# A change to a kernel

A Trainium2 kernel in raw Bass. Each change is traced through the code before it is run; then its result is given, and at the end why.

## The inputs

From the reference program:

~~~python
kernel_name = 'mk_seq_postln_d2_jaxref_r8_15b184'
~~~

The reference program's inputs, by name, type and shape:

~~~text
L0_attn_x: float32 [4, 1024, 128]
L0_attn_Wqkv: float32 [384, 128]
L0_attn_Wout: float32 [128, 128]
L0_ffn_Wg: float32 [8, 128]
L0_ffn_W1: float32 [8, 256, 128]
L0_ffn_W2: float32 [8, 256, 128]
L0_ffn_W3: float32 [8, 128, 256]
L1_attn_w_qkv: float32 [384, 128]
L1_attn_w_out: float32 [128, 128]
L1_attn_b_out: float32 [128]
L1_ffn_rW1: float32 [128, 256]
L1_ffn_rb1: float32 [256]
L1_ffn_rW2: float32 [256, 4]
L1_ffn_rb2: float32 [4]
L1_ffn_We1: float32 [4, 128, 512]
L1_ffn_be1: float32 [4, 512]
L1_ffn_We2: float32 [4, 512, 128]
L1_ffn_be2: float32 [4, 128]
~~~

## The kernel

This version passes the check below. Parts that the changes do not touch are left out, as marked.

~~~python
from contextlib import ExitStack
import numpy as np
import concourse.bass as bass
from concourse import mybir
ALU = mybir.AluOpType
ACT = mybir.ActivationFunctionType
AXX = mybir.AxisListType.X
F32 = mybir.dt.float32
F32R = mybir.dt.float32r
U32 = mybir.dt.uint32
P = 128
B, T, D, H = 4, 1024, 128, 16
DK = D // H
NTOK = B * T
CH = 512
TPC = CH // P
CPB = T // CH
KT = T // P
NT = NTOK // P
HG = 4
G = H // HG
NG = B * G
SLOT = 32
E0, F0 = 8, 256
E1, F1 = 4, 512
NH = E0 * F0 // P
# ... lines 27 to 30 left out
NS = 2
NP = 4
AHEAD = 3
VW = P + SLOT
# ... lines 35 to 38 left out
        for kt in range(KT if not causal else (qc + 1) * TPC):
# ... lines 40 to 44 left out
class Layer:
    def __init__(self, n, sem):
        self.n = n
# ... lines 48 to 67 stand in the diff
        self.v_staged = sem(f"l{n}_v_staged")
        self.scores_ready = sem(f"l{n}_scores_ready")
        self.exp_done = sem(f"l{n}_exp_done")
        self.act_hi = sem(f"l{n}_act_hi")
        self.dve_hi = sem(f"l{n}_dve_hi")
        self.dve_lo = sem(f"l{n}_dve_lo")
        self.pool_lo = sem(f"l{n}_pool_lo")
# ... lines 75 to 78 left out
        self.spare_free = sem(f"l{n}_spare_free")
        self.chain = sem(f"l{n}_chain")
        self.normed = sem(f"l{n}_normed")
# ... lines 82 to 100 stand in the diff
        if s < 0:
            return (i - 1, s + self.S) if prev else None
        if s >= self.S:
            return (i + 1, s - self.S) if nxt else None
        return i, s
class Chain:
    def __init__(self, eng, sem):
        self.eng, self.sem, self.base, self.n = eng, sem, 0, 0
    def at(self, base):
        self.base, self.n = base, 0
    def link(self, ins, apart=None):
        self.n += 1
        ins.then_inc(self.sem, 1)
        self.eng.wait_ge(self.sem, self.base + self.n)
        if apart is not None:
            self.eng.sem_inc(apart, 1)
def build_program(nc, d, out):
    with ExitStack() as ctx:
        def sb(name, shape, dt=F32):
            return ctx.enter_context(nc.sbuf_tensor(name, shape, dt))
        def sem(name):
            return ctx.enter_context(nc.semaphore(name))
        bank = [ctx.enter_context(nc.psum_tensor(f"bank{i}", [P, CH], F32)) for i in range(4)]
        score = [ctx.enter_context(nc.psum_tensor(f"score{i}", [P, 2, CH], F32)) for i in range(NS)]
        hbank = [score[0][:, 0, :], score[0][:, 1, :], score[1][:, 0, :], score[1][:, 1, :]]
        ident = sb("ident", [P, P])
        tri = sb("tri", [P, P])
        expert_row = sb("expert_row", [2 * E0, E0, P], F32R)
        iota8 = sb("iota8", [P, E0])
        w_qkv0 = sb("w_qkv0", [P, 3, P])
        w_qkv1 = sb("w_qkv1", [P, 5, P])
        w_o = [sb(f"w_o{n}", [P, D]) for n in range(2)]
        b_o1 = sb("b_o1", [P, D])
# ... lines 134 to 138 left out
        rb2 = sb("rb2", [P, E1])
        be1 = sb("be1", [P, NH])
        be2 = sb("be2", [2 * E0, D])
        x_tm = sb("x_tm", [P, NT, D])
        v_all = sb("v_all", [P, NT, D])
# ... lines 144 to 158 left out
        with ExitStack() as overlay:
            def osb(name, shape, dt=F32):
                return overlay.enter_context(nc.sbuf_tensor(name, shape, dt))
            k_st = [osb(f"k_st{p}", [P, HG, T], F32R) for p in range(2)]
            q_st = [osb(f"q_st{p}", [P, T], F32R) for p in range(2)]
            v_st = osb("v_st", v_st_shape, F32R)
            probs = [osb(f"probs{p}", [P, 2, CH]) for p in range(NP)]
            p_hi = [osb(f"p_hi{p}", [P, 2, CH], F32R) for p in range(NP)]
            p_lo = [osb(f"p_lo{p}", [P, 2, CH], F32R) for p in range(NP)]
            o_sb = osb("o_sb", [P, CH])
            o_lo = osb("o_lo", [P, TPC, HG, DK])
            o_sum = osb("o_sum", [P, TPC, HG, DK])
            o_rcp = osb("o_rcp", [P, TPC, HG])
            negmax_h = osb("negmax_h", [P, KT, HG, 2])
# ... lines 173 to 178 stand in the diff
            xt = [osb(f"xt{i}", [P, CH]) for i in range(2)]
            xt2 = xt[1]
            x_hi = [osb(f"x_hi{i}", [P, CH], F32R) for i in range(2)]
# ... lines 182 to 207 stand in the diff
        we2_loaded = sem("we2_loaded")
        rows_ready = sem("rows_ready")
        w_upper = sem("w_upper")
        w_lower = sem("w_lower")
# ... lines 212 to 220 stand in the diff
                self.x_turned = sem(f"st{n}_x_turned")
                self.xt_ready = sem(f"st{n}_xt_ready")
                self.qkv_ready = sem(f"st{n}_qkv_ready")
                self.halves_hi = sem(f"st{n}_halves_hi")
                self.halves_lo = sem(f"st{n}_halves_lo")
                self.v_saved = sem(f"st{n}_v_saved")
# ... lines 227 to 233 stand in the diff
                self.o_turned = sem(f"st{n}_o_turned")
                self.ot_ready = sem(f"st{n}_ot_ready")
# ... lines 236 to 269 left out
                    self.xt2_ready = sem("st1_xt2_ready")
                else:
# ... lines 272 to 283 stand in the diff
            return i // G, i % G
        def o_bank(L, qc):
            return bank[qc] if L.causal else bank[0]
        def pe_max_job(pe, L, i, p, m):
            qt, j, half = m // (HG * 2), m // 2 % HG, m % 2
            pe.wait_ge(L.smax_free, i * L.max_jobs + m + 1)
            nc.tensor.matmul(bank[1 + m % 2][:, :], q_st[p][:, qt * P:(qt + 1) * P],
# ... lines 291 to 298 stand in the diff
                                           negmax2[:, half * TPC + t, :], ident[:, :])
            last.then_inc(L.spare_ready, 1)
        def pe_norm(pe, L, chunk, job):
            pe.wait_ge(L.o_saved, chunk + 1)
            pe.wait_ge(L.spare_free, job + 1)
            for t in range(TPC):
                last = nc.tensor.transpose(bank[3][:, t * P:(t + 1) * P], o_sb[:, t * P:(t + 1) * P], ident[:, :])
            last.then_inc(L.spare_ready, 1)
        def pe_scores(pe, L, i, p, s):
            qc, kt, hp, q0, w, _ = L.steps[s]
            pe.wait_ge(L.exp_done, i * L.S + s + 1)
            for a in range(2):
                j = 2 * hp + a
# ... lines 312 to 370 stand in the diff
            with pe.Fori(0, NG // 2 - 1) as u:
# ... lines 372 to 378 stand in the diff
            act.wait_ge(L.pv_done, i * L.S + s + 1)
            nc.scalar.activation(probs[s % NP][:, :, 0:w], score[s % NS][:, :, 0:w], ACT.Exp,
                                 scale=SCALE).then_inc(L.exp_done, 1)
        def wait_probs(eng, L, i, s):
            if L.causal:
                eng.wait_ge(L.clip_done, i * L.S + s + 1)
            else:
                eng.wait_ge(L.exp_done, NS + i * L.S + s + 1)
        def act_hi(act, L, i, s):
            if L.hi_on[s] != "act":
                return
            w = L.steps[s][4]
# ... lines 391 to 402 stand in the diff
                    act_exp(act, L, *ahead)
# ... lines 404 to 418 stand in the diff
                    act_hi(act, L, 0, s)
            act_round(act, L, 0, 0, False, True)
            with act.Fori(0, NG // 2 - 1) as u:
# ... lines 422 to 425 left out
        def dve_clip(dve, L, i, s):
            qc, kt, hp, q0, w, _ = L.steps[s]
# ... lines 428 to 431 left out
            if q0 == kt * P:
                dve_chain[0].link(ins)
                ins = nc.vector.tensor_tensor(e[:, :, 0:P], e[:, :, 0:P],
# ... lines 435 to 450 left out
        def dve_norm(dve, L, job, tile, g):
            c = dve_chain[0]
            turned = bank[3][:, :].rearrange("p (t j c) -> p t j c", t=TPC, j=HG)
            dve.wait_ge(L.spare_ready, job + 1)
            nc.vector.reciprocal(o_rcp[:, :, :], turned[:, :, :, DK])
            c.link(nc.vector.tensor_copy(o_lo[:, :, :, :], turned[:, :, :, LO:LO + DK]))
            c.link(nc.vector.tensor_tensor(o_sum[:, :, :, :], turned[:, :, :, 0:DK], o_lo[:, :, :, :], ALU.add))
            dve.sem_inc(L.spare_free, 1)
            dst = o_tm[:, bass.ds(tile, TPC), bass.ds(g * HG * DK, HG * DK)].rearrange("p t (j c) -> p t j c", c=DK)
            nc.vector.tensor_tensor(dst, o_sum[:, :, :, :],
                                    o_rcp[:, :, :, None].broadcast_to([P, TPC, HG, DK]),
                                    ALU.mult).then_inc(L.normed, 1)
        def dve_max_job(dve, L, i, m):
            qt, j, half = m // (HG * 2), m // 2 % HG, m % 2
# ... lines 465 to 486 stand in the diff
                    nc.vector.tensor_copy(o_sb[:, :], o_bank(L, qc)[:, :]).then_inc(L.o_saved, 1)
                    dve.wait_ge(L.o_saved, CPB * i + qc + 1)
                    dve.sem_inc(L.o_free, 1)
                ahead = L.around(i, s + AHEAD, prev, nxt)
                if ahead:
# ... lines 492 to 516 stand in the diff
                dve_hi(dve, L, 0, s)
                if s < AHEAD - 1:
                    lower_half(dve, nc.vector, L, 0, s, "dve", L.dve_lo)
            dve_round(dve, L, 0, False, True)
            total = c.n
            per = links(L, True, True)
            with dve.Fori(0, NG // 2 - 1) as u:
                for k in range(2):
                    c.at(total + (2 * u + k) * per)
                    dve_round(dve, L, 2 * u + 1 + k, True, True)
                    assert c.n == per
# ... lines 528 to 534 stand in the diff
                "p t (j c) -> p (t j) c", c=DK)
            dst = v_st[:, kt, :].rearrange("p (j c) -> p j c", c=VW)
            nc.gpsimd.tensor_copy(dst[:, :, 0:DK], src).then_inc(v_upper, 1)
            pool.wait_ge(v_upper, L.n * NG * KT + KT * i + kt + 1)
            pool.sem_inc(apart_pool, 1)
            nc.gpsimd.tensor_tensor(dst[:, :, LO:LO + DK], src, dst[:, :, 0:DK].bitcast(F32),
                                    ALU.subtract).then_inc(L.v_staged, 1)
        def pool_round(pool, L, i, prev, nxt):
            for s in range(L.S):
                ahead = L.around(i, s + AHEAD - 1, prev, nxt)
                if ahead:
                    lower_half(pool, nc.gpsimd, L, *ahead, "pool", L.pool_lo)
                if nxt:
                    for kt in range(KT):
                        if L.v_used[kt] == s - 1 or (s == L.S - 1 and L.v_used[kt] == s):
# ... lines 550 to 555 stand in the diff
            pool.wait_ge(fills, FILLS + 2 * L.n + 1)
            nc.gpsimd.memset(v_st[:, :, :].bitcast(F32).rearrange("p t (j c) -> p t j c", c=VW)[:, :, :, DK:DK + 1],
                             1.0).then_inc(fills, 1)
            pool.wait_ge(fills, FILLS + 2 * L.n + 2)
# ... lines 560 to 567 left out
            pool_round(pool, L, NG - 1, True, False)
# ... lines 569 to 622 stand in the diff
        for pl, steps in ((plan[0], (1, 2, 3, 4, 5, 6, 7, 8, 10, 11, None, 12, 13, 14)),
# ... lines 624 to 626 left out
        SPC = NH
        n_exp = [E0, E1]
        def wait_used(eng, signal, count):
# ... lines 630 to 633 left out
        def pe_hidden(pe, st, c, par, n, layer):
# ... lines 635 to 639 left out
            for k in range(2 if layer == 0 else 1):
                for a, (w, x) in enumerate(((w_hi[k], x_hi[par]), (w_lo[k], x_hi[par]), (w_hi[k], x_lo[par]))):
                    last = nc.tensor.matmul(hbank[2 * k + n % 2], w[:, slice_of(n)], x[:, :], start=(a == 0),
# ... lines 643 to 1003 left out
        def pool_end(pool, st, layer):
# ... lines 1005 to 1011 left out
            for c in (2 * B - 2, 2 * B - 1):
                pc.at(2 + 2 * (2 * B - 2) + c - (2 * B - 2))
# ... lines 1014 to 1043 stand in the diff
                sp.dma_start(w_raw[k][:, :], d[name]).then_inc(raw_loaded[k], 16)
            sp.dma_start(rope_a[:, :], d["rope_a"]).then_inc(w_loaded, 16)
            sp.dma_start(rope_b[:, :], d["rope_b"]).then_inc(w_loaded, 16)
            st = stages[1]
            with sp.Fori(0, B) as b:
# ... lines 1049 to 1055 stand in the diff
            sp_attention(sp, layers[1])
            sp.wait_ge(layers[1].normed, CPB * NG)
            sp.dma_start(w_raw[0][:, :], d["we1"]).then_inc(raw_loaded[0], 16)
            sp.dma_start(we2[:, :, :], d["we2"]).then_inc(we2_loaded, 16)
            st = stages[2]
            with sp.Fori(0, 2 * B) as c:
                sp.wait_ge(st.norm2, c + 1)
                sp.dma_start(out_tiles[:, bass.ds(c * TPC, TPC), :], x_out[:, :, :]).then_inc(st.stored, 16)
                sp.wait_ge(st.stored, 16 * (c + 1))
# ... lines 1065 to 1074 stand in the diff
            pool_attention(pool, layers[1])
# ... lines 1076 to 1091 stand in the diff
            act.wait_ge(stages[1].done, 2 * B + 1)
            act_attention(act, layers[1])
            act_end(act, stages[2], 1)
        @block.vector
        def _(dve):
            for L in layers:
                dve.sem_inc(L.exp_done, NS)
                dve.sem_inc(L.pv_done, NP)
                dve.sem_inc(L.o_free, 2 if L.causal else 1)
                dve.sem_inc(L.spare_free, 1)
            dve.sem_inc(layers[1].smax_free, NS)
            for st in stages[1:]:
                dve.sem_inc(st.s_done, NS)
                dve.sem_inc(st.gbc_saved, 1)
# ... lines 1106 to 1127 stand in the diff
            dve_end(dve, stages[1], 0)
            dve.wait_ge(stages[1].done, 2 * B + 1)
            dve_attention(dve, layers[1])
            dve.wait_ge(layers[1].normed, CPB * NG)
# ... lines 1132 to 1147 stand in the diff
            pe.wait_ge(stages[1].done, 2 * B + 1)
            pe_attention(pe, layers[1])
            pe_end(pe, stages[2], 1)
_IN_NAMES = ["x", "ident", "tri", "expert_row", "iota8", "w_qkv0", "w_qkv1", "w_o0", "w_o1", "rope_a",
             "rope_b", "b_o1", "wg", "w1", "w2", "w3", "rw1", "rb1", "rw2", "rb2", "we1", "be1", "we2", "be2"]
def _layout(i):
# ... lines 1154 to 1162 left out
    o["iota8"] = np.tile(np.arange(E0, dtype=f), (P, 1))
# ... lines 1164 to 1172 left out
    o["rope_a"] = c(np.tile(np.concatenate([cos, sin]), (H, 1)))
    o["rope_b"] = c(np.tile(np.concatenate([-sin, cos]), (H, 1)))
# ... lines 1175 to 1201 left out
~~~

## The check

Each version is built for the chip and then run in the instruction-level simulator with its race detector on. The run must end, and the outputs must be finite and agree with the reference within bounds. A version can fail by a data race, a semaphore race, a deadlock, NaN or inf, wrong values, a read of memory that it has not written, or a refusal by the build. The simulator fills memory that was never written with NaN and refuses most reads of bytes that still belong to an earlier tile.

## Change 1, to the kernel above

~~~diff
--- before.py
+++ after.py
@@ -48,20 +48,24 @@
         self.causal = n == 0
         self.steps = steps_of(self.causal)
         self.S = len(self.steps)
+        self.loads = 4 * HG if self.causal else 2 * HG + 2
         assert self.S % NP == 0 and self.S % NS == 0
         self.last = [s for s, x in enumerate(self.steps) if x[5]]
         if self.causal:
-            self.hi_on = ["act"] * self.S
+            self.hi_on = ["dve" if s % 6 == 2 else "act" for s in range(self.S)]
             self.lo_on = ["pool" if s % 2 else "dve" for s in range(self.S)]
         else:
-            self.hi_on = ["dve" if s > 25 and s % 2 else "act" for s in range(self.S)]
-            self.lo_on = ["pool" if s <= 25 and s % 4 else "dve" for s in range(self.S)]
+            self.hi_on = ["act"] * self.S
+            self.lo_on = ["pool" if s % 4 else "dve" for s in range(self.S)]
+        self.whole = [s for s in range(self.S) if s % 4 == 0] if self.causal else []
+        for s in self.whole:
+            self.hi_on[s] = self.lo_on[s] = None
         self.norm_prev, self.norm_0 = 2, self.last[0] + 3
-        self.max_from = 1
-        self.turn = [] if self.causal else [24, 25]
-        self.jobs0 = 1 + len(self.turn)
-        self.jobs = 2 + len(self.turn)
         self.max_jobs = 0 if self.causal else KT * HG * 2
+        self.max_step = 10
+        self.turn_here = None if self.causal else 11
+        self.turn_next = None if self.causal else 27
+        self.jobs = 2 if self.causal else 4
         self.v_used = [max(s for s, x in enumerate(self.steps) if x[1] == kt) for kt in range(KT)]
         self.stacks_loaded = [sem(f"l{n}_stacks_loaded{p}") for p in range(2)]
         self.zeroed = sem(f"l{n}_zeroed")
@@ -82,19 +86,25 @@
         if self.causal:
             self.clip_done = sem(f"l{n}_clip_done")
         else:
-            self.aug_loaded = [sem(f"l{n}_aug_loaded{p}") for p in range(2)]
+            self.aug_loaded = [[sem(f"l{n}_aug_loaded{p}{h}") for h in range(CPB)] for p in range(2)]
             self.smax_ready = sem(f"l{n}_smax_ready")
             self.smax_free = sem(f"l{n}_smax_free")
             self.negmax_ready = sem(f"l{n}_negmax_ready")
-    def spare_base(self, i):
-        return self.jobs0 + len(self.turn) + self.jobs * (i - 1)
-    def max_jobs_at(self, s):
-        if self.causal or s < self.max_from:
-            return range(0)
-        k = s - self.max_from
-        per = self.turn[0] - self.max_from
-        return range(min(self.max_jobs * k // per, self.max_jobs),
-                     min(self.max_jobs * (k + 1) // per, self.max_jobs))
+    def job_norm_prev(self, i):
+        return self.jobs * i - (1 if self.causal else 0)
+    def job_turn_here(self, i):
+        return self.jobs * i + 1
+    def job_norm_0(self, i):
+        return self.jobs * i + (0 if self.causal else 2)
+    def job_turn_next(self, i):
+        return self.jobs * i + 3
+    def max_jobs_at(self, s, nxt):
+        if self.causal:
+            return []
+        first = 2 * (s - self.max_step)
+        if first < 0:
+            return [(0, first + k + 2 * self.S) for k in range(2)]
+        return [(1, first + k) for k in range(2)] if nxt else []
     def count(self, on, who, i, s):
         return i * on.count(who) + on[:s + 1].count(who)
     def around(self, i, s, prev, nxt):
@@ -173,6 +183,8 @@
             negmax = osb("negmax", [P, KT, HG])
             negmax2 = osb("negmax2", [P, KT, 2 * HG])
             negmax_t = osb("negmax_t", [2 * HG, T], F32R)
+            ones_t = osb("ones_t", [HG, T])
+            zeros_t = osb("zeros_t", [HG, T])
         with ExitStack() as overlay:
             xs = [osb(f"xs{i}", [P, TPC, D]) for i in range(2)]
             x_out = osb("x_out", [P, TPC, D])
@@ -182,26 +194,28 @@
             x_lo = [osb(f"x_lo{i}", [P, CH], F32R) for i in range(2)]
             os_ = osb("os_", [P, TPC, D])
             ot = osb("ot", [P, CH])
-            rope_a = osb("rope_a", [P, T])
-            rope_b = osb("rope_b", [P, T])
             gate_bc = [osb(f"gate_bc{i}", [P, CH]) for i in range(2)]
             act_s = [osb(f"act_s{i}", [P, CH]) for i in range(2)]
             lin_u = [osb(f"lin_u{i}", [P, CH]) for i in range(2)]
             hid = [osb(f"hid{i}", [P, CH]) for i in range(2)]
             y_sb = osb("y_sb", [P, CH])
             res = [osb(f"res{i}", [P, TPC, D]) for i in range(2)]
-            rot = [osb(f"rot{i}", [P, CH]) for i in range(4)]
-            qk_hi = [osb(f"qk_hi{i}", [P, CH]) for i in range(2)]
-            qk_lo = [osb(f"qk_lo{i}", [P, CH]) for i in range(2)]
-            rh = osb("rh", [P, 2, CH])
+            qk_hi = [osb(f"qk_hi{i}", [P, CH]) for i in range(4)]
+            qk_lo = [osb(f"qk_lo{i}", [P, CH]) for i in range(4)]
             expert_raw = osb("expert_raw", [2 * E0, E0, P])
             gate_t = osb("gate_t", [2 * E0, CH], F32R)
             w_raw = [osb(f"w_raw{k}", [P, NH * P]) for k in range(2)]
             w_hi = [osb(f"w_hi{k}", [P, NH * P], F32R) for k in range(2)]
             w_lo = [osb(f"w_lo{k}", [P, NH * P], F32R) for k in range(2)]
-            we2 = osb("we2", [P, NH, P])
-        q_scr = [nc.dram_tensor(f"q_scr{n}", [B, 4, P, T], F32, kind="Internal").ap() for n in range(2)]
-        k_scr = [nc.dram_tensor(f"k_scr{n}", [B, 4, P, T], F32, kind="Internal").ap() for n in range(2)]
+            with ExitStack() as layer_only:
+                rope_a = layer_only.enter_context(nc.sbuf_tensor("rope_a", [P, T], F32))
+                rope_b = layer_only.enter_context(nc.sbuf_tensor("rope_b", [P, T], F32))
+                rot = [layer_only.enter_context(nc.sbuf_tensor(f"rot{i}", [P, CH], F32)) for i in range(4)]
+            with ExitStack() as layer_only:
+                rh = layer_only.enter_context(nc.sbuf_tensor("rh", [P, 2, CH], F32))
+                we2 = layer_only.enter_context(nc.sbuf_tensor("we2", [P, NH, P], F32))
+        q_scr = [nc.dram_tensor(f"q_scr{n}", [B, 2 + n, P, T], F32, kind="Internal").ap() for n in range(2)]
+        k_scr = [nc.dram_tensor(f"k_scr{n}", [B, 2 + n, P, T], F32, kind="Internal").ap() for n in range(2)]
         const_loaded = sem("const_loaded")
         w_loaded = sem("w_loaded")
         raw_loaded = [sem(f"raw_loaded{k}") for k in range(2)]
@@ -212,9 +226,10 @@
         fills = sem("fills")
         apart = sem("apart")
         v_upper = sem("v_upper")
-        FILLS = 3
+        FILLS = 1
         apart_pool = sem("apart_pool")
-        ones_stored = sem("ones_stored")
+        first_loaded = sem("first_loaded")
+        ones_loaded = sem("ones_loaded")
         layers = [Layer(n, sem) for n in range(2)]
         class Stage:
             def __init__(self, n):
@@ -227,7 +242,8 @@
                 self.stored = sem(f"st{n}_stored")
                 self.done = sem(f"st{n}_done")
                 if n == 0:
-                    self.x_in = sem("st0_x_in")
+                    self.x_in = [sem(f"st0_x_in{p}") for p in range(2)]
+                    self.pair_stored = [sem(f"st0_pair_stored{p}") for p in range(2)]
                     return
                 self.norm = sem(f"st{n}_norm")
                 self.o_in = sem(f"st{n}_o_in")
@@ -272,12 +288,12 @@
                     self.rh_ready = sem("st2_rh_ready")
         stages = [Stage(n) for n in range(3)]
         block = ctx.enter_context(nc.Block())
-        CONSTS = [(ident, "ident"), (tri, "tri"),
-                  (iota8, "iota8"), (w_qkv0, "w_qkv0"), (w_o[0], "w_o0"), (w_o[1], "w_o1")]
+        FIRST = [(ident, "ident"), (w_qkv0, "w_qkv0")]
+        CONSTS = [(tri, "tri"), (iota8, "iota8"), (w_o[0], "w_o0"), (w_o[1], "w_o1"), (expert_raw, "expert_row")]
         WEIGHTS = [(w_qkv1, "w_qkv1"), (wg, "wg"), (w3, "w3"), (rw1, "rw1"), (rb1, "rb1"), (rw2, "rw2"),
                    (be1, "be1"), (be2, "be2")]
-        ALL_CONSTS = 16 * (len(CONSTS) + 2)
-        ALL_W = 16 * (len(WEIGHTS) + 4)
+        ALL_CONSTS = 16 * len(CONSTS)
+        ALL_W = 16 * (len(WEIGHTS) + 5)
         x_tiles = d["x"].rearrange("(t p) c -> p t c", p=P)
         out_tiles = out.rearrange("(t p) c -> p t c", p=P)
         def bg(i):
@@ -291,8 +307,7 @@
                              k_st[p][:, j, half * CH:(half + 1) * CH],
                              start=True, stop=True).then_inc(L.smax_ready, 1)
         def pe_turn(pe, L, i, half, job):
-            if half == 0:
-                pe.wait_ge(L.negmax_ready, i + 1)
+            pe.wait_ge(L.negmax_ready, CPB * i + half + 1)
             pe.wait_ge(L.spare_free, job + 1)
             for t in range(TPC):
                 last = nc.tensor.transpose(bank[3][0:2 * HG, t * P:(t + 1) * P],
@@ -312,59 +327,65 @@
                 last = nc.tensor.matmul(score[s % NS][:, a, 0:w], k_st[p][:, j, kt * P:(kt + 1) * P],
                                         q_st[p][:, q0:q0 + w], start=True, stop=True)
             last.then_inc(L.scores_ready, 1)
-        def pe_loaded(pe, L, i, p):
-            if L.causal:
-                pe.wait_ge(L.stacks_loaded[p], 16 * 2 * HG * (i // 2 + 1))
-            else:
-                pe.wait_ge(L.aug_loaded[p], 16 * 2 * (i // 2 + 1))
+        def pe_loaded(pe, L, i, p, s):
+            if L.causal and s == 0:
+                pe.wait_ge(L.stacks_loaded[p], 16 * L.loads * (i // 2 + 1))
+            if not L.causal and s in (0, L.S // CPB):
+                pe.wait_ge(L.aug_loaded[p][s // (L.S // CPB)], 16 * 2 * (i // 2 + 1))
         def pe_values(pe, L, i, s):
             qc, kt, hp, q0, w, last_step = L.steps[s]
-            if L.hi_on[s] == "act":
-                pe.wait_ge(L.act_hi, L.count(L.hi_on, "act", i, s))
-            lo = L.dve_lo if L.lo_on[s] == "dve" else L.pool_lo
-            pe.wait_ge(lo, L.count(L.lo_on, L.lo_on[s], i, s))
+            if s in L.whole:
+                wait_probs(pe, L, i, s)
+            else:
+                if L.hi_on[s] == "act":
+                    pe.wait_ge(L.act_hi, L.count(L.hi_on, "act", i, s))
+                lo = L.dve_lo if L.lo_on[s] == "dve" else L.pool_lo
+                pe.wait_ge(lo, L.count(L.lo_on, L.lo_on[s], i, s))
             if hp == 0 and L.steps.index([x for x in L.steps if x[1] == kt][0]) == s:
                 pe.wait_ge(L.v_staged, KT * i + kt + 1)
             if kt == 0 and hp == 0:
                 pe.wait_ge(L.o_free, CPB * i + qc + 1)
             for a in range(2):
                 j = 2 * hp + a
-                for k, half in enumerate((p_hi, p_lo)):
+                v = v_st[:, kt, j * P:(j + 1) * P]
+                parts = [(v.bitcast(F32), probs)] if s in L.whole else [(v, p_hi), (v, p_lo)]
+                for k, (v, part) in enumerate(parts):
                     last = nc.tensor.matmul(o_bank(L, qc)[:, q0 - qc * CH:q0 - qc * CH + w],
-                                            v_st[:, kt, j * P:(j + 1) * P], half[s % NP][:, a, 0:w],
+                                            v, part[s % NP][:, a, 0:w],
                                             start=(kt == 0 and j == 0 and k == 0),
-                                            stop=(last_step and a == 1 and k == 1))
+                                            stop=(last_step and a == 1 and part is parts[-1][1]))
             last.then_inc(L.pv_done, 1)
         def pe_round(pe, L, i, p, prev, nxt):
-            base = L.spare_base(i) if prev else len(L.turn)
-            n0 = 1 if prev else 0
             for s in range(L.S):
                 ahead = L.around(i, s + AHEAD, prev, nxt)
                 if ahead:
-                    if ahead[1] == 0:
-                        pe_loaded(pe, L, ahead[0], 1 - p)
-                    pe_scores(pe, L, ahead[0], p if s + AHEAD < L.S else 1 - p, ahead[1])
+                    ap = p if s + AHEAD < L.S else 1 - p
+                    pe_loaded(pe, L, ahead[0], ap, ahead[1])
+                    pe_scores(pe, L, ahead[0], ap, ahead[1])
+                jobs = L.max_jobs_at(s, nxt)
+                for k, m in jobs[:1]:
+                    if m == 0:
+                        pe.wait_ge(L.stacks_loaded[1 - p], 16 * L.loads * ((i + 1) // 2 + 1))
+                    pe_max_job(pe, L, i + k, (1 - p) if k else p, m)
                 pe_values(pe, L, i, s)
-                if nxt:
-                    if s == L.max_from and not L.causal:
-                        pe.wait_ge(L.stacks_loaded[1 - p], 16 * 2 * HG * ((i + 1) // 2 + 1))
-                    for m in L.max_jobs_at(s):
-                        pe_max_job(pe, L, i + 1, 1 - p, m)
+                for k, m in jobs[1:]:
+                    pe_max_job(pe, L, i + k, (1 - p) if k else p, m)
                 if prev and s == L.norm_prev:
-                    pe_norm(pe, L, CPB * i - 1, base)
+                    pe_norm(pe, L, CPB * i - 1, L.job_norm_prev(i))
+                if s == L.turn_here:
+                    pe_turn(pe, L, i, 1, L.job_turn_here(i))
                 if s == L.norm_0:
-                    pe_norm(pe, L, CPB * i, base + n0)
-                if nxt and s in L.turn:
-                    h = L.turn.index(s)
-                    pe_turn(pe, L, i + 1, h, base + n0 + 1 + h)
+                    pe_norm(pe, L, CPB * i, L.job_norm_0(i))
+                if nxt and s == L.turn_next:
+                    pe_turn(pe, L, i + 1, 0, L.job_turn_next(i))
         def pe_attention(pe, L):
-            pe.wait_ge(L.stacks_loaded[0], 16 * 2 * HG)
+            pe.wait_ge(L.stacks_loaded[0], 16 * L.loads)
             if not L.causal:
-                for m in range(L.max_jobs):
+                pe.wait_ge(ones_loaded, 16 * 2 * HG)
+                for m in range(first_max_jobs(L)):
                     pe_max_job(pe, L, 0, 0, m)
-                for h in range(2):
-                    pe_turn(pe, L, 0, h, h)
-            pe_loaded(pe, L, 0, 0)
+                pe_turn(pe, L, 0, 0, 0)
+            pe_loaded(pe, L, 0, 0, 0)
             for s in range(AHEAD):
                 pe_scores(pe, L, 0, 0, s)
             pe_round(pe, L, 0, 0, False, True)
@@ -372,7 +393,9 @@
                 pe_round(pe, L, 2 * u + 1, 1, True, True)
                 pe_round(pe, L, 2 * u + 2, 0, True, True)
             pe_round(pe, L, NG - 1, 1, True, False)
-            pe_norm(pe, L, CPB * NG - 1, L.spare_base(NG - 1) + 2)
+            pe_norm(pe, L, CPB * NG - 1, L.jobs * NG - 1)
+        def first_max_jobs(L):
+            return 2 * (L.S - L.max_step)
         def act_exp(act, L, i, s):
             w = L.steps[s][4]
             act.wait_ge(L.scores_ready, i * L.S + s + 1)
@@ -391,12 +414,13 @@
             wait_probs(act, L, i, s)
             nc.scalar.activation(p_hi[s % NP][:, :, 0:w], probs[s % NP][:, :, 0:w],
                                  ACT.Copy).then_inc(L.act_hi, 1)
-        def act_turn(act, L, half, job):
+        def act_turn(act, L, i, p, half, job):
+            if not isinstance(i, int) or i > 0:
+                act.wait_ge(L.aug_loaded[1 - p][half], 32 * ((i - 1) // 2 + 1))
             act.wait_ge(L.spare_ready, job + 1)
             nc.scalar.activation(negmax_t[:, half * CH:(half + 1) * CH], bank[3][0:2 * HG, :],
                                  ACT.Copy).then_inc(L.spare_free, 1)
         def act_round(act, L, i, p, prev, nxt):
-            base = (L.spare_base(i) + 2) if prev else len(L.turn) + 1
             for s in range(L.S):
                 ahead = L.around(i, s + AHEAD, prev, nxt)
                 if ahead:
@@ -404,15 +428,13 @@
                 ahead = L.around(i, s + AHEAD - (1 if L.causal else 0), prev, nxt)
                 if ahead:
                     act_hi(act, L, *ahead)
-                if nxt and s in L.turn:
-                    h = L.turn.index(s)
-                    if h == 0:
-                        act.wait_ge(L.aug_loaded[p], 32 * (i // 2 + 1))
-                    act_turn(act, L, h, base + h)
+                if s == L.turn_here:
+                    act_turn(act, L, i, p, 1, L.job_turn_here(i))
+                if nxt and s == L.turn_next:
+                    act_turn(act, L, i + 1, 1 - p, 0, L.job_turn_next(i))
         def act_attention(act, L):
             if not L.causal:
-                act_turn(act, L, 0, 0)
-                act_turn(act, L, 1, 1)
+                act_turn(act, L, 0, 0, 0, 0)
             for s in range(AHEAD):
                 act_exp(act, L, 0, s)
                 if not L.causal or s < AHEAD - 1:
@@ -465,22 +487,26 @@
             dve.wait_ge(L.smax_ready, i * L.max_jobs + m + 1)
             nc.vector.tensor_reduce(negmax_h[:, qt, j, half:half + 1], bank[1 + m % 2][:, :], AXX, ALU.max,
                                     negate=True).then_inc(L.smax_free, 1)
-        def dve_negmax(dve, L, i):
-            dve.wait_ge(L.smax_free, NS + (i + 1) * L.max_jobs)
+        def dve_negmax(dve, L, i, half):
+            q = slice(half * TPC, (half + 1) * TPC)
+            dve.wait_ge(L.smax_free, NS + i * L.max_jobs + (half + 1) * (L.max_jobs // CPB))
             c = dve_chain[0]
-            c.link(nc.vector.tensor_tensor(negmax[:, :, :], negmax_h[:, :, :, 0], negmax_h[:, :, :, 1], ALU.min))
-            c.link(nc.vector.tensor_copy(negmax2[:, :, 0:HG].bitcast(F32R), negmax[:, :, :]))
-            nc.vector.tensor_tensor(negmax2[:, :, HG:2 * HG].bitcast(F32R), negmax[:, :, :],
-                                    negmax2[:, :, 0:HG], ALU.subtract).then_inc(L.negmax_ready, 1)
+            c.link(nc.vector.tensor_tensor(negmax[:, q, :], negmax_h[:, q, :, 0], negmax_h[:, q, :, 1], ALU.min))
+            c.link(nc.vector.tensor_copy(negmax2[:, q, 0:HG].bitcast(F32R), negmax[:, q, :]))
+            nc.vector.tensor_tensor(negmax2[:, q, HG:2 * HG].bitcast(F32R), negmax[:, q, :],
+                                    negmax2[:, q, 0:HG], ALU.subtract).then_inc(L.negmax_ready, 1)
+        def dve_max_step(dve, L, i, jobs):
+            for k, m in jobs:
+                dve_max_job(dve, L, i + k, m)
+                if (m + 1) % (L.max_jobs // CPB) == 0:
+                    dve_negmax(dve, L, i + k, (m + 1) // (L.max_jobs // CPB) - 1)
         def clips(L, steps):
             return sum(L.causal and L.steps[s][3] == L.steps[s][1] * P for s in steps)
         def links(L, prev, nxt):
-            n = 2 * (1 + prev) + (2 if nxt and not L.causal else 0)
+            n = 2 * (1 + prev) + (0 if L.causal else 2 * (1 + nxt))
             return n + clips(L, range(0 if nxt else AHEAD, L.S))
         def dve_round(dve, L, i, prev, nxt):
             b, g = bg(i)
-            base = L.spare_base(i) if prev else len(L.turn)
-            n0 = 1 if prev else 0
             for s, (qc, kt, hp, q0, w, last_step) in enumerate(L.steps):
                 if last_step:
                     dve.wait_ge(L.pv_done, NP + i * L.S + s + 1)
@@ -492,25 +518,20 @@
                     if L.causal:
                         dve_clip(dve, L, *ahead)
                     dve_hi(dve, L, *ahead)
+                dve_max_step(dve, L, i, L.max_jobs_at(s, nxt)[:1])
                 ahead = L.around(i, s + AHEAD - 1, prev, nxt)
                 if ahead:
                     lower_half(dve, nc.vector, L, *ahead, "dve", L.dve_lo)
-                if nxt:
-                    for m in L.max_jobs_at(s):
-                        dve_max_job(dve, L, i + 1, m)
-                        if m == L.max_jobs - 1:
-                            dve_negmax(dve, L, i + 1)
+                dve_max_step(dve, L, i, L.max_jobs_at(s, nxt)[1:])
                 if prev and s == L.norm_prev:
                     pb, pg = bg(i - 1)
-                    dve_norm(dve, L, base, pb * KT + TPC, pg)
+                    dve_norm(dve, L, L.job_norm_prev(i), pb * KT + TPC, pg)
                 if s == L.norm_0:
-                    dve_norm(dve, L, base + n0, b * KT, g)
+                    dve_norm(dve, L, L.job_norm_0(i), b * KT, g)
         def dve_attention(dve, L):
             c = dve_chain[0] = Chain(dve, L.chain)
             if not L.causal:
-                for m in range(L.max_jobs):
-                    dve_max_job(dve, L, 0, m)
-                dve_negmax(dve, L, 0)
+                dve_max_step(dve, L, 0, [(0, m) for m in range(first_max_jobs(L))])
             for s in range(AHEAD):
                 if L.causal:
                     dve_clip(dve, L, 0, s)
@@ -528,7 +549,7 @@
             total += (NG - 2) * per
             c.at(total)
             dve_round(dve, L, NG - 1, True, False)
-            dve_norm(dve, L, L.spare_base(NG - 1) + 2, (B - 1) * KT + TPC, G - 1)
+            dve_norm(dve, L, L.jobs * NG - 1, (B - 1) * KT + TPC, G - 1)
         def pool_stage_v(pool, L, i, kt):
             b, g = bg(i)
             src = v_all[:, bass.ds(b * KT + kt, 1), bass.ds(g * HG * DK, HG * DK)].rearrange(
@@ -550,6 +571,11 @@
                             pool.wait_ge(L.pv_done, NP + i * L.S + L.v_used[kt] + 1)
                             pool_stage_v(pool, L, i + 1, kt)
         def pool_attention(pool, L):
+            if not L.causal:
+                nc.gpsimd.memset(ones_t[:, :], 1.0)
+                nc.gpsimd.memset(zeros_t[:, :], 0.0)
+                for p in range(2):
+                    nc.gpsimd.memset(q_st[p][:, :].bitcast(F32), 0.0)
             for p in range(2):
                 nc.gpsimd.memset(k_st[p][:, :, :].bitcast(F32), 0.0).then_inc(L.zeroed, 1)
             nc.gpsimd.memset(v_st[:, :, :].bitcast(F32), 0.0).then_inc(fills, 1)
@@ -569,54 +595,90 @@
         def sp_load_stacks(sp, L, i, p):
             b, g = bg(i)
             for j in range(HG):
-                r = slice(SLOT * j, SLOT * (j + 1))
-                for scr, dst in ((k_scr, k_st[p][r, j, :]), (q_scr, q_st[p][r, :])):
-                    src = scr[L.n][bass.ds(b, 1), :, bass.ds(g * HG * DK + j * DK, DK), :]
-                    sp.dma_start(dst.bitcast(F32),
-                                 src.rearrange("b t c n -> (b t) c n")).then_inc(L.stacks_loaded[p], 16)
-        def sp_load_aug(sp, L, i, p):
-            sp.wait_ge(L.spare_free, 1 + (len(L.turn) if isinstance(i, int) and i == 0
-                                          else L.spare_base(i)))
+                def halves(scr, first, n):
+                    return scr[L.n][bass.ds(b, 1), first:first + n, bass.ds(g * HG * DK + j * DK, DK), :].rearrange(
+                        "b t c n -> (b t) c n")
+                r = SLOT * j
+                if L.causal:
+                    for t in range(2):
+                        rt = slice(r + 2 * DK * t, r + 2 * DK * (t + 1))
+                        sp.dma_start(k_st[p][rt, j, :].bitcast(F32), halves(k_scr, 0, 2)).then_inc(L.stacks_loaded[p], 16)
+                        sp.dma_start(q_st[p][rt, :].bitcast(F32),
+                                     halves(q_scr, t, 1).broadcast_to([2, DK, T])).then_inc(L.stacks_loaded[p], 16)
+                else:
+                    rt = slice(r, r + 3 * DK)
+                    sp.dma_start(k_st[p][rt, j, :].bitcast(F32), halves(k_scr, 0, 3)).then_inc(L.stacks_loaded[p], 16)
+                    sp.dma_start(q_st[p][rt, :].bitcast(F32), halves(q_scr, 0, 3)).then_inc(L.stacks_loaded[p], 16)
+            if not L.causal:
+                for k in range(2):
+                    sp.dma_start(aug_rows(p, k), zeros_t[:, :]).then_inc(L.stacks_loaded[p], 16)
+        def aug_rows(p, k):
+            r = 3 * DK + k
+            return q_st[p][r:r + SLOT * (HG - 1) + 1:SLOT, :].bitcast(F32)
+        def sp_load_aug(sp, L, i, p, half):
+            first = isinstance(i, int) and i == 0
+            job = L.job_turn_here(i) if half else 0 if first else L.job_turn_next(i - 1)
+            sp.wait_ge(L.spare_free, 1 + job + 1)
+            q = slice(half * CH, (half + 1) * CH)
             for k in range(2):
-                r = 3 * DK + k
-                sp.dma_start(q_st[p][r:r + SLOT * (HG - 1) + 1:SLOT, :].bitcast(F32),
-                             negmax_t[k * HG:(k + 1) * HG, :].bitcast(F32)).then_inc(L.aug_loaded[p], 16)
+                sp.dma_start(aug_rows(p, k)[:, q],
+                             negmax_t[k * HG:(k + 1) * HG, q].bitcast(F32)).then_inc(L.aug_loaded[p][half], 16)
         def sp_attention(sp, L):
-            sp.wait_ge(L.zeroed, 1)
-            sp_load_stacks(sp, L, 0, 0)
-            sp.wait_ge(L.zeroed, 2)
-            sp_load_stacks(sp, L, 1, 1)
-            if not L.causal:
-                sp_load_aug(sp, L, 0, 0)
-            if not L.causal:
-                sp_load_aug(sp, L, 1, 1)
+            for p in range(2):
+                sp.wait_ge(L.zeroed, p + 1)
+                if not L.causal:
+                    for j in range(HG):
+                        r = SLOT * j + 3 * DK
+                        sp.dma_start(k_st[p][r:r + 2, j, :].bitcast(F32), ones_t[0:2, :]).then_inc(ones_loaded, 16)
+                sp_load_stacks(sp, L, p, p)
+            if L.causal:
+                for t, name in WEIGHTS:
+                    sp.dma_start(t[tuple(slice(None) for _ in t.shape)], d[name]).then_inc(w_loaded, 16)
+                sp.dma_start(x_tm[:, :, :], x_tiles).then_inc(w_loaded, 16)
+                sp.dma_start(b_o1[:, :], d["b_o1"].broadcast_to([P, D])).then_inc(w_loaded, 16)
+                sp.dma_start(rb2[:, :], d["rb2"].broadcast_to([P, E1])).then_inc(w_loaded, 16)
+            else:
+                sp_load_aug(sp, L, 0, 0, 0)
+                sp_load_aug(sp, L, 0, 0, 1)
+                sp_load_aug(sp, L, 1, 1, 0)
             with sp.Fori(0, NG // 2 - 1) as u:
                 for k in range(2):
                     i = 2 * u + 2 + k
                     sp.wait_ge(L.scores_ready, (i - 1) * L.S)
                     sp_load_stacks(sp, L, i, k)
                     if not L.causal:
-                        sp_load_aug(sp, L, i, k)
+                        sp_load_aug(sp, L, i - 1, 1 - k, 1)
+                        sp_load_aug(sp, L, i, k, 0)
+            if not L.causal:
+                sp_load_aug(sp, L, NG - 1, 1, 1)
         def pe_turn_tiles(dst, src):
             for t in range(TPC):
                 last = nc.tensor.transpose(dst[:, t * P:(t + 1) * P], src[:, t, :], ident[:, :])
             return last
-        def pe_qkv(st, w, x):
+        def pe_qkv(st, w, x, par):
             for a in range(2):
-                nc.tensor.matmul(hbank[a], w[:, a, :], x[:, :], start=True, stop=True)
+                nc.tensor.matmul(hbank[2 * par + a], w[:, a, :], x[:, :], start=True, stop=True)
             for t in range(TPC):
-                last = nc.tensor.matmul(bank[0][:, t * P:(t + 1) * P], x[:, t * P:(t + 1) * P], w[:, 2, :],
+                last = nc.tensor.matmul(bank[par][:, t * P:(t + 1) * P], x[:, t * P:(t + 1) * P], w[:, 2, :],
                                         start=True, stop=True)
             last.then_inc(st.qkv_ready, 1)
         def sp_store_halves(sp, st, n, c, b, hh):
             sp.wait_ge(st.halves_lo, 2 * (c + 1))
             sp.wait_ge(st.halves_hi, 2 * (c + 1))
-            for a, scr, order in ((0, q_scr, "hhll" if n == 0 else "hhl"), (1, k_scr, "hlhl" if n == 0 else "hlh")):
+            for a, scr, order in ((0, q_scr, "hhl"), (1, k_scr, "hlh")):
                 for t, what in enumerate(order):
                     src = qk_hi[a] if what == "h" else qk_lo[a]
                     dst = scr[n][bass.ds(b, 1), t, :, hh * CH:(hh + 1) * CH].rearrange("b c n -> (b c) n")
                     sp.dma_start(dst, src[:, :]).then_inc(st.stored, 16)
-        STORES = [8 * 16, 6 * 16]
+        STORES = 6 * 16
+        def sp_store_pair(sp, st, c, b, hh):
+            sp.wait_ge(st.halves_lo, 2 * (c + 1))
+            sp.wait_ge(st.halves_hi, 2 * (c + 1))
+            for a, scr in ((0, q_scr), (1, k_scr)):
+                for t, half in enumerate((qk_hi, qk_lo)):
+                    dst = scr[0][bass.ds(b, 1), t, :, hh * CH:(hh + 1) * CH].rearrange("b c n -> (b c) n")
+                    sp.dma_start(dst, half[2 * hh + a][:, :]).then_inc(st.pair_stored[hh], 16)
+        PAIR = 4 * 16
         class Beside:
             pass
         plan = [Beside(), Beside()]
@@ -1014,30 +1076,27 @@
                 pool_back(pool, pc, st, c, layer)
         @block.sync
         def _(sp):
+            def load_x(c):
+                sp.dma_start(xs[c % 2][:, :, :], x_tiles[:, bass.ds(c * TPC, TPC), :]).then_inc(st.x_in[c % 2], 16)
+            st = stages[0]
+            for t, name in FIRST:
+                sp.dma_start(t[tuple(slice(None) for _ in t.shape)], d[name]).then_inc(first_loaded, 16)
+            load_x(0)
+            load_x(1)
             for t, name in CONSTS:
                 sp.dma_start(t[tuple(slice(None) for _ in t.shape)], d[name]).then_inc(const_loaded, 16)
-            sp.dma_start(expert_raw[:, :, :], d["expert_row"]).then_inc(const_loaded, 16)
-            sp.dma_start(x_tm[:, :, :], x_tiles).then_inc(const_loaded, 16)
-            for t, name in WEIGHTS:
-                sp.dma_start(t[tuple(slice(None) for _ in t.shape)], d[name]).then_inc(w_loaded, 16)
-            sp.dma_start(b_o1[:, :], d["b_o1"].broadcast_to([P, D])).then_inc(w_loaded, 16)
-            sp.dma_start(rb2[:, :], d["rb2"].broadcast_to([P, E1])).then_inc(w_loaded, 16)
-            sp.wait_ge(fills, FILLS)
-            for b in range(B):
-                for hh in range(2):
-                    sp.dma_start(k_scr[1][b, 3, :, hh * CH:(hh + 1) * CH],
-                                 gate_bc[0][:, :]).then_inc(ones_stored, 16)
-                    sp.dma_start(q_scr[1][b, 3, :, hh * CH:(hh + 1) * CH],
-                                 gate_bc[1][:, :]).then_inc(ones_stored, 16)
-            sp.wait_ge(ones_stored, 16 * 4 * B)
-            st = stages[0]
-            with sp.Fori(0, B) as b:
+            with sp.Fori(0, B - 1) as b:
                 for hh in range(2):
                     c = 2 * b + hh
+                    sp_store_pair(sp, st, c, b, hh)
                     sp.wait_ge(st.x_turned, c + 1)
-                    sp.dma_start(xs[0][:, :, :], x_tiles[:, bass.ds(c * TPC, TPC), :]).then_inc(st.x_in, 16)
-                    sp_store_halves(sp, st, 0, c, b, hh)
-            sp.wait_ge(st.stored, STORES[0] * 2 * B)
+                    sp.dma_start(xs[hh][:, :, :],
+                                 x_tiles[:, bass.ds((c + 2) * TPC, TPC), :]).then_inc(st.x_in[hh], 16)
+            for hh in range(2):
+                sp_store_pair(sp, st, 2 * (B - 1) + hh, B - 1, hh)
+            for hh in range(2):
+                sp.wait_ge(st.pair_stored[hh], PAIR * (B + 1))
+            sp.sem_inc(st.done, 1)
             sp_attention(sp, layers[0])
             sp.wait_ge(layers[0].normed, CPB * NG)
             for k, name in enumerate(("w1", "w2")):
@@ -1049,7 +1108,7 @@
                 for hh in range(2):
                     c = 2 * b + hh
                     sp_store_halves(sp, st, 1, c, b, hh)
-                    sp.wait_ge(st.stored, STORES[1] * (c + 1))
+                    sp.wait_ge(st.stored, STORES * (c + 1))
                     sp.wait_ge(st.v_saved, c + 1)
                     sp.wait_ge(st.x_kept, c + 1)
                     sp.sem_inc(st.done, 1)
@@ -1065,10 +1124,10 @@
                 sp.sem_inc(st.done, 1)
         @block.gpsimd
         def _(pool):
-            nc.gpsimd.memset(gate_bc[0][:, :], 1.0).then_inc(fills, 1)
-            nc.gpsimd.memset(gate_bc[1][:, :], 0.0).then_inc(fills, 1)
             nc.gpsimd.memset(mhalf[:, :], -0.5).then_inc(fills, 1)
-            pool.wait_ge(stages[0].done, 2 * B + 1)
+            pool.wait_ge(rows_ready, 1)
+            pool.wait_ge(stages[0].done, 1)
+            pool.wait_ge(stages[0].v_saved, 2 * B + 2)
             pool_attention(pool, layers[0])
             pool_end(pool, stages[1], 0)
             pool.wait_ge(stages[1].done, 2 * B + 1)
@@ -1076,16 +1135,21 @@
             pool_end(pool, stages[2], 1)
         @block.scalar
         def _(act):
+            st = stages[0]
+            with act.Fori(0, B) as u:
+                for par in range(2):
+                    c = 2 * u + par
+                    act.wait_ge(st.x_turned, c + 1)
+                    nc.scalar.activation(xt[par][:, :], bank[3 - par][:, :], ACT.Copy).then_inc(st.xt_ready, 1)
+                    act.wait_ge(st.qkv_ready, c + 1)
+                    act.wait_ge(st.pair_stored[par], PAIR * (u + 1))
+                    for a in range(2):
+                        nc.scalar.activation(qk_hi[2 * par + a][:, :].bitcast(F32R), hbank[2 * par + a],
+                                             ACT.Copy).then_inc(st.halves_hi, 1)
             act.wait_ge(const_loaded, ALL_CONSTS)
             nc.scalar.activation(expert_row[:, :, :], expert_raw[:, :, :], ACT.Copy).then_inc(rows_ready, 1)
-            st = stages[0]
-            with act.Fori(0, 2 * B) as c:
-                act.wait_ge(st.x_turned, c + 2)
-                nc.scalar.activation(xt[0][:, :], bank[3][:, :], ACT.Copy).then_inc(st.xt_ready, 1)
-                act.wait_ge(st.qkv_ready, c + 1)
-                act.wait_ge(st.done, c + 1)
-                for a in range(2):
-                    nc.scalar.activation(qk_hi[a][:, :].bitcast(F32R), hbank[a], ACT.Copy).then_inc(st.halves_hi, 1)
+            act.wait_ge(rows_ready, 1)
+            act.wait_ge(stages[0].done, 1)
             act_attention(act, layers[0])
             act.wait_ge(w_loaded, ALL_W)
             act_end(act, stages[1], 0)
@@ -1106,22 +1170,24 @@
                 dve.sem_inc(st.y_saved, 1)
                 dve.sem_inc(st.done, 1)
             dve.sem_inc(stages[1].u_done, NS)
-            dve.sem_inc(stages[0].x_turned, 1)
-            dve.sem_inc(stages[0].done, 1)
-            dve.wait_ge(const_loaded, ALL_CONSTS)
+            for par in range(2):
+                dve.sem_inc(stages[0].pair_stored[par], PAIR)
+            dve.sem_inc(stages[0].v_saved, 2)
             dve.wait_ge(fills, FILLS)
             st = stages[0]
-            with dve.Fori(0, 2 * B) as c:
-                dve.wait_ge(st.qkv_ready, c + 1)
-                for a in range(2):
-                    dve.wait_ge(st.halves_hi, 2 * c + a + 1)
-                    nc.vector.tensor_tensor(qk_lo[a][:, :].bitcast(F32R), hbank[a], qk_hi[a][:, :],
-                                            ALU.subtract).then_inc(st.halves_lo, 1)
-                nc.vector.tensor_copy(v_all[:, bass.ds(c * TPC, TPC), :],
-                                      bank[0][:, :].rearrange("p (t c) -> p t c", c=D)).then_inc(st.v_saved, 1)
-                dve.wait_ge(st.stored, STORES[0] * (c + 1))
-                dve.wait_ge(st.v_saved, c + 1)
-                dve.sem_inc(st.done, 1)
+            with dve.Fori(0, B) as u:
+                for par in range(2):
+                    c = 2 * u + par
+                    dve.wait_ge(st.qkv_ready, c + 1)
+                    for a in range(2):
+                        dve.wait_ge(st.halves_hi, 2 * c + a + 1)
+                        nc.vector.tensor_tensor(qk_lo[2 * par + a][:, :].bitcast(F32R), hbank[2 * par + a],
+                                                qk_hi[2 * par + a][:, :], ALU.subtract).then_inc(st.halves_lo, 1)
+                    nc.vector.tensor_copy(v_all[:, bass.ds(c * TPC, TPC), :],
+                                          bank[par][:, :].rearrange("p (t c) -> p t c", c=D)).then_inc(st.v_saved, 1)
+            dve.wait_ge(const_loaded, ALL_CONSTS)
+            dve.wait_ge(rows_ready, 1)
+            dve.wait_ge(stages[0].done, 1)
             dve_attention(dve, layers[0])
             dve.wait_ge(w_loaded, ALL_W)
             dve.wait_ge(layers[0].normed, CPB * NG)
@@ -1132,16 +1198,18 @@
             dve_end(dve, stages[2], 1)
         @block.tensor
         def _(pe):
+            pe.wait_ge(first_loaded, 16 * len(FIRST))
+            st = stages[0]
+            with pe.Fori(0, B) as u:
+                for par in range(2):
+                    c = 2 * u + par
+                    pe.wait_ge(st.x_in[par], 16 * (u + 1))
+                    pe_turn_tiles(bank[3 - par], xs[par]).then_inc(st.x_turned, 1)
+                    pe.wait_ge(st.xt_ready, c + 1)
+                    pe.wait_ge(st.v_saved, c + 1)
+                    pe_qkv(st, w_qkv0, xt[par], par)
+            pe.wait_ge(st.v_saved, 2 * B + 2)
             pe.wait_ge(const_loaded, ALL_CONSTS)
-            pe.wait_ge(fills, FILLS)
-            st = stages[0]
-            with pe.Fori(0, 2 * B) as c:
-                pe.wait_ge(st.x_in, 16 * (c + 1))
-                pe_turn_tiles(bank[3], xs[0]).then_inc(st.x_turned, 1)
-                pe.wait_ge(st.xt_ready, c + 1)
-                pe.wait_ge(st.done, c + 1)
-                pe_qkv(st, w_qkv0, xt[0])
-            pe.wait_ge(st.v_saved, 2 * B)
             pe_attention(pe, layers[0])
             pe.wait_ge(w_loaded, ALL_W)
             pe_end(pe, stages[1], 0)
~~~

### Trace

1. Hunks in order.
- Layer tables: `loads`, `hi_on`/`lo_on`, `whole`, `max_step`, `turn_here`/`turn_next`, job numbering, `aug_loaded[p][h]`, `max_jobs_at`.
- SBUF: `ones_t`, `zeros_t`; four `qk_hi`/`qk_lo`; `rope_a`, `rope_b`, `rot` share space with `rh`, `we2`. In DRAM: smaller `q_scr`, `k_scr`.
- Semaphores: `FILLS` 1, `first_loaded`, `ones_loaded`, `x_in[2]`, `pair_stored[2]`.
- Constants: `FIRST`; `x_tm`, weights and biases move to `w_loaded`.
- PE: `pe_turn`, `pe_loaded`, `pe_values`, `pe_round`. ACT: `act_turn`. DVE: `dve_negmax`, `dve_max_step`.
- Pool memsets; SP stack and aug loads; stage 0 rebuilt with two parities on SP, ACT, DVE and PE.

2. Stage 0, inputs. The SP loop runs b=0..2 and loads chunks 2..7 after `load_x(0)`, `load_x(1)`. Chunk c+2 goes to `xs[hh]` after `x_turned` c+1, so the transposes of c have read it. PE waits `x_in[par]` 16*(u+1); each parity has one load in flight, as the Trainium skill's DMA page advises for a counted semaphore.

3. Stage 0, PSUM. Can `pe_qkv(c)` overwrite `hbank[2*par+a]` or `bank[par]` too early? It waits `v_saved` c+1 with 2 preset, so c=2 needs 3: chunk 0's V copy is done. DVE's subtractions precede that copy on its FIFO queue, and each waited for `halves_hi`, so ACT's reads are done too. Turned tiles use banks 3 and 2; V uses 0 and 1; Q/K use the four score banks. DVE reads `hbank[0]` only after ACT leaves it, while ACT may be on `hbank[1]`, a different bank.

4. Stage 0, stores. ACT waits `pair_stored[par]` 64*(u+1). u=0: the preset 64. u=1: 128, so chunk par's four stores landed before `qk_hi[2*par+a]` is rewritten. u=3: 256. DVE rewrites `qk_lo` only after `halves_hi`, so it inherits that wait. SP ends at PAIR*(B+1)=320=64+4*64, exact. Could DMA counts stand in for the preset? Chunk 0's stores need `halves_hi`, which comes after ACT's first wait, so no.

5. Does stage 0 stall? PE c=2 needs load 2; SP needs store 0 and `x_turned` 1; store 0 needs ACT and DVE on chunk 0, which need qkv 0 and no later chunk. ACT c=2 needs store 0. No cycle.

6. Overlay handover. `expert_raw` is read by ACT after its loop. Pool waits `rows_ready`, `stages[0].done` and `v_saved` 10=2+8 before its memsets. SP loads only after `zeroed`; DVE and ACT wait for `rows_ready` and `done`. With `FILLS`=1, one memset (`mhalf`) counts; layer n then waits 1+2n+1, matching.

7. Moved constants: `ALL_W` = 16*(8+5); the five are `x_tm`, `b_o1`, `rb2`, `rope_a`, `rope_b`. `CONSTS` has five entries and `ALL_CONSTS` follows. PE, ACT and DVE wait `ALL_W` before their end stages. `pool_end` has no direct wait and its lines are left out; the printed lines show no early reader.

8. Layer 0 stacks. DK=8. K rows 0..15 and 16..31 of a slot are each hi,lo; Q rows 0..15 are hi twice, 16..31 lo twice. All four products form. Four loads per head, 16 in all, equal `4 * HG`. All 128 Q rows are written, so no memset is needed. The step-0 broadcast is a source, which the skill permits.

9. Layer 0 values. S=8+16=24. Whole steps are 0,4,...,20. DVE rounds 2 and 14 (8 and 20 are overridden); ACT rounds the rest. Lower halves: pool odd, DVE s%4==2. Whole steps read `probs` in float32 with `v.bitcast(F32)`, a matched pair. PE waits `clip_done`; `act_exp` waits `pv_done` before refilling `probs[s % NP]`, so read and rewrite are ordered. Start falls at steps 0 and 8, each with one part and k=0. Last steps 7 and 23 have two parts, and the stop goes to `p_lo`. Do `None` entries break helpers? `act_hi` returns when the entry is not "act"; `lower_half` and `dve_hi` lie in lines left out.

10. Layer 1 max jobs. S=32, 64 jobs. Startup runs 2*(32-10)=44. Round i, s=0: 44,45; s=9: 62,63; s=10 starts group i+1 at 0; s=31 gives 42,43. Jobs 0..31 finish at s=25, before `turn_next`=27; jobs 32..63 at s=9, before `turn_here`=11. Scores of step 16 are issued at s=13. `smax_free` thresholds 2+64i+32 and +64 match.

11. Bank 3 jobs, layer 1: startup 0; round 0 has 1 (s=11), 2 (s=18), 3 (s=27); round 1 starts at 4. Round 15 has no job 63, and the final norm takes 4*16-1=63. Layer 0: 0, then 1,2, up to final 31. SP's `1 + job + 1` matches the preset.

12. SP order. Before the loop it waits for aug(0,0), (0,1), (1,0); the last needs round 0 at s=27, which needs no group-2 load. For i=2 it waits 32 scores, loads group 2, then aug(1,1) from round 1 s=11 and aug(2,0) from s=27. Group 2's maxima begin at round 1 s=10, after its load was issued. The last iteration i=15 leaves aug(15,1), issued after the loop. No cycle appears.

13. Could aug data enter a maximum? Jobs 44..63 read Q columns from 640; aug half 0 writes 0..511. Half 1 waits until job 63 is reduced. `zeros_t` is loaded per group and counted in `loads`=2*4+2, which PE awaits at m==0. Rows 26..31 were memset to 0 in both stacks. K's ones rows are awaited through `ones_loaded` 128=8 DMAs.

14. Reuse of `negmax_t`: ACT waits `aug_loaded[1-p][half]` at 32*((i-1)//2+1). i=1: 32 on p=0; i=2: 32 on p=1; i=3: 64 on p=0. `negmax2` halves are rewritten after newer `smax_ready` counts, which follow the old transposes on PE. New stacks wait for all scores of group i-2, ordering the zero loads after the earlier reads.

15. DVE chain: a middle round has two norms and two negmaxes, 8 links; `links` gives 4+4. Startup's extra two are inside `total`.

16. DVE against PE in round i: at s=15 DVE waits for pv 15; PE's earlier jobs need only reductions of step 14, and step 15's lower half is pool's. At 31, likewise. No hold-up.

17. Space: the attention overlay grows by 8 KiB; the end overlay gains 8 KiB of halves and saves 12 by sharing. `rope` is last used in stage 1, and `we2` is loaded after layer 1's `normed`.

18. Weighing: no fault was found. The riskiest new access is the aug load into `q_st` while half-1 maxima still read that stack; `sp_load_aug`'s `spare_free` wait and the split `q` columns close it. Helpers left out leave a residue. The forecast is a pass.

Verdict before the run: it passes the check (chance of passing: 84 in 100).

### Result

The version passed the check.

## Why change 1 passed

A near version failed with a data race:

~~~text
RaceCondition: Single-core race (core 0)
WRITE(q_st0) without proper synchronization with prior op READ(q_st0) which is PE instruction #3574, but this WRITE is only synchronized with PE instructions through #3568. The current op is SDMA packets on HWDGE queue of SP (qSPDynamicHW) engines 0,1,2,3 (#394 on engine 0).
Prior Instruction I-10518 :  PE Matmult wait:S[l1_smax_free]>=6 out=[dt.float32@bank2_set:[[512, 128], [1, 512]]] in=[dt.float32r@k_st0_set+2560:[[4096, 128], [1, 512]], dt.float32r@q_st0_set:[[1024, 128], [1, 128]]] start_tensor_calc=True stop_tensor_calc=True tile_size=(128, 128) tile_position=(0, 0)  update:S[l1_smax_ready]++1
[cut]
~~~

From that version to this one:

~~~diff
--- before.py
+++ after.py
@@ -394,5 +394,5 @@
                 pe_round(pe, L, 2 * u + 2, 0, True, True)
             pe_round(pe, L, NG - 1, 1, True, False)
-            pe_norm(pe, L, CPB * NG - 1, L.job_norm_prev(NG))
+            pe_norm(pe, L, CPB * NG - 1, L.jobs * NG - 1)
         def first_max_jobs(L):
             return 2 * (L.S - L.max_step)
@@ -550,5 +550,5 @@
             c.at(total)
             dve_round(dve, L, NG - 1, True, False)
-            dve_norm(dve, L, L.job_norm_prev(NG), (B - 1) * KT + TPC, G - 1)
+            dve_norm(dve, L, L.jobs * NG - 1, (B - 1) * KT + TPC, G - 1)
         def pool_stage_v(pool, L, i, kt):
             b, g = bg(i)
@@ -617,5 +617,6 @@
             return q_st[p][r:r + SLOT * (HG - 1) + 1:SLOT, :].bitcast(F32)
         def sp_load_aug(sp, L, i, p, half):
-            job = L.job_turn_here(i) if half else L.job_turn_next(i - 1)
+            first = isinstance(i, int) and i == 0
+            job = L.job_turn_here(i) if half else 0 if first else L.job_turn_next(i - 1)
             sp.wait_ge(L.spare_free, 1 + job + 1)
             q = slice(half * CH, (half + 1) * CH)
~~~

In layer 1 the aug DMA writes rows of `q_st` while maxima matmuls may still read them. It is kept right by `sp.wait_ge(L.spare_free, 1 + job + 1)` with the right job number. For group 0, half 0, the job is 0, so SP waits for 2: the preset 1 plus ACT's release after `act_turn`. That follows `pe_turn`, which follows `negmax_ready`, which follows 32 reductions. Jobs 0..31, the readers of columns 0..511, are then finished; jobs 32..43 read from column 512.

The near version took `L.job_turn_next(i - 1)` for i=0: 4*(-1)+3 = -1, so the wait was for 1, which the preset alone meets. The message names the PE read: `smax_free` >= 6, bank2 and `k_st0` offset 2560 = 2*1024+512 give job 5 (qt 0, head 2, half 1). The writer is likely `sp_load_aug(sp, L, 0, 0, 0)`: four rows, and the message shows engines 0 to 3. `0 if first` closes it. The rule is in the code's counts.

The near version's last norm used `job_norm_prev(NG)` = 64. Only jobs 0..62 come before it, so `spare_free` reaches 64 and not the 65 awaited: likely a hang, not run. `L.jobs * NG - 1` gives 63.

On a chip. No chip run of this version is shown, and a pass in the simulator leaves that open.

The trace in hindsight. The forecast was right. Steps 11 and 13 decided it, and step 18 names the aug load that the near version broke, though there it raced a half-0 maximum (job 5), not a half-1 one. The recount agrees: startup 44 jobs, jobs 0..31 done at s=25, job 44 reading from column 640, final norm 63, `loads` 10, 8 ones DMAs. One line of step 1 is false: only `x_tm` moves to `w_loaded`; the weights and biases already counted there and are only loaded later. Step 11 says the SP formula matches the preset without working out group 0's threshold, which is 2. Step 13 covers jobs 44..63 but not 32..43, which also stay at column 512 and above. Steps 7, 9 and 17 rest partly on left-out lines: `pool_end`, the `None` entries in `lower_half` and `dve_hi`, and the last use of the rope tables. The pass settles these for the simulator.

To carry over. When a change renumbers jobs behind a preset counting semaphore, work out the first and last group's threshold by hand: an index of i-1 at i=0 can fall to a value that the preset alone meets, and a skipped last job shifts the final count.
